# A change to a kernel

A Trainium2 kernel in raw Bass. Each change is traced through the code before it is run; then its result is given, and at the end why.

## The inputs

The reference program's inputs, by name, type and shape:

~~~text
L0_attn_a_x: float32 [8, 256, 128]
L0_attn_a_Wq: float32 [128, 128]
L0_attn_a_Wk: float32 [128, 128]
L0_attn_a_Wv: float32 [128, 128]
L0_attn_a_Wo: float32 [128, 128]
L0_attn_b_w_qkv: float32 [128, 3072]
L0_attn_b_w_out: float32 [1024, 128]
L0_ffn_gate_w: float32 [8, 128]
L0_ffn_gate_b: float32 [8]
L0_ffn_w1: float32 [8, 256, 128]
L0_ffn_b1: float32 [8, 256]
L0_ffn_w3: float32 [8, 256, 128]
L0_ffn_b3: float32 [8, 256]
L0_ffn_w2: float32 [8, 128, 128]
L0_ffn_b2: float32 [8, 128]
L0_ffn_sw1: float32 [256, 128]
L0_ffn_sb1: float32 [256]
L0_ffn_sw3: float32 [256, 128]
L0_ffn_sb3: float32 [256]
L0_ffn_sw2: float32 [128, 128]
L0_ffn_sb2: float32 [128]
L1_attn_a_W_Q: float32 [128, 128]
L1_attn_a_W_K: float32 [128, 128]
L1_attn_a_W_V: float32 [128, 128]
L1_attn_a_W_O: float32 [128, 128]
L1_attn_b_W_up: float32 [128, 256]
L1_attn_b_b_up: float32 [256]
L1_attn_b_conv_w: float32 [128, 3]
L1_attn_b_conv_b: float32 [128]
L1_attn_b_W_delta: float32 [128, 128]
L1_attn_b_b_delta: float32 [128]
L1_attn_b_W_B: float32 [128, 64]
L1_attn_b_b_B: float32 [64]
L1_attn_b_W_C: float32 [128, 64]
L1_attn_b_b_C: float32 [64]
L1_attn_b_A_log: float32 [128, 64]
L1_attn_b_D_skip: float32 [128]
L1_attn_b_W_down: float32 [128, 128]
L1_attn_b_b_down: float32 [128]
L1_ffn_gate_w: float32 [32, 128]
L1_ffn_w_gate_up: float32 [32, 128, 128]
L1_ffn_w_down: float32 [32, 64, 128]
L1_ffn_shared_w_gate_up: float32 [128, 128]
L1_ffn_shared_w_down: float32 [64, 128]
~~~

## The kernel

This version passes the check below. Parts that the changes do not touch are left out, as marked.

~~~python
from contextlib import ExitStack
import concourse.bass as bass
from concourse import mybir
LAYERS = 8
PASSES = 4
ALU = mybir.AluOpType
ACT = mybir.ActivationFunctionType
AX_X = mybir.AxisListType.X
F32 = mybir.dt.float32
BF16 = mybir.dt.bfloat16
F32R = mybir.dt.float32r
P = 128
T = 512
NT = T // P
L = 256
NB = T // L
H = 16
DA = 8
DB = 64
# ... lines 20 to 23 left out
WARM = {"first": 4, "squares": 1, "norm": 6, "features": 10, "rotary": 12, "conv": 8, "parts": 24, "residual": 3}
# ... lines 25 to 31 left out
def tables():
    const = layout([("mean", P), ("centre", P), ("ident", P), ("trib", 3 * P), ("cosq", L), ("sinq", L),
                    ("cosk", L), ("sink", L), ("keep", T), ("heads", P), ("hot", 2 * P), ("rows", 4), ("eps", 1),
                    ("seg0", NT * E0), ("seg1", NT * E1)])
    half = layout([("sel0", (E0 + 1) * P), ("sel1", (E1 // 2) * P), ("pick", 16 * P), ("lower", P), ("ones", P),
                   ("identb", P)])
    groups = [
        layout([("wq", P), ("wk", P)] + [(f"{w}{e}", P) for w in ("wv", "wo") for e in range(DA)]),
        layout([("gate", E0), ("gate_b", E0), ("b1g", 9), ("b1l", 9), ("b3g", 9), ("b3l", 9), ("b2", P)]
               + [(f"w2{e}", P) for e in range(E0 + 1)]),
        layout([("wqkv", 3 * H * DB), ("wout", H * DB)]),
        layout([("wq", P), ("wqf", P), ("wk", P), ("wkf", P), ("wv", P), ("wo", P)]),
# ... lines 44 to 50 stand in the diff
def up_tables():
    return [layout([(f"{w}{e}", P) for e in range(E0 + 1) for w in ("w1g", "w3g", "w1l", "w3l")]),
            layout([(f"{w}{p}", P) for p in range(E1 // 2) for w in ("g", "u")])]
class Core:
    def __init__(self, nc, ctx, const_in, half_in, weights_in, up_in):
        self.nc, self.ctx = nc, ctx
        self.const_in, self.half_in, self.weights_in, self.up_in = const_in, half_in, weights_in, up_in
        self.const_at, self.half_at, self.group_at = tables()
        sb = self.sb
# ... lines 60 to 71 left out
        self.bank = [self.banks[:, i, :] for i in range(8)]
# ... lines 73 to 79 left out
    def sb(self, name, shape, dt=F32):
        return self.ctx.enter_context(self.nc.sbuf_tensor(name, shape, dt))
# ... lines 82 to 87 left out
    def load_tables(self, sp):
        sp.dma_start(self.half[:], self.half_in).then_inc(self.half_loaded, 16)
        sp.dma_start(self.weights[0][:], self.weights_in[0]).then_inc(self.w_loaded[0], 16)
        sp.dma_start(self.up_whole[0][:], self.up_in[0]).then_inc(self.up_loaded[0], 16)
        for g in range(1, 6):
            sp.dma_start(self.weights[g][:], self.weights_in[g]).then_inc(self.w_loaded[g], 16)
# ... lines 94 to 96 left out
    def h(self, name):
        at, width = self.half_at[0][name]
        return self.half[:, at:at + width]
    def w(self, g, name):
        at, width = self.group_at[g][0][name]
        return self.weights[g][:, at:at + width]
# ... lines 103 to 105 left out
    def semaphores(self, layer, names):
        self.older.close()
        self.older, self.newer = self.newer, self.ctx.enter_context(ExitStack())
        return {n: self.newer.enter_context(self.nc.semaphore(f"{layer}_{n}")) for n in names}
# ... lines 110 to 114 left out
def runs(nums):
    found = []
    for n in nums:
        if found and found[-1].stop == n:
            found[-1] = range(found[-1].start, n + 1)
        else:
            found.append(range(n, n + 1))
# ... lines 122 to 124 left out
    def link(ins):
        count[0] += 1
        ins.then_inc(sem, 1)
        engine.wait_ge(sem, count[0])
# ... lines 129 to 132 left out
def halves():
    return [slice(b * L, (b + 1) * L) for b in range(NB)]
def keep_clock(k, pe, n, bank=5):
    for _ in range(n):
        pe.matmul(k.bank[bank][:], k.h("identb"), k.half[:, 0:512], start=True, stop=True)
def norm_tensor(k, pe, s, p):
    for n, cols in enumerate(halves()):
        pe.matmul(k.bank[6 + n][:, 0:L], k.c("centre"), k.x[:, p, cols], start=True, stop=True).then_inc(s["n_cent"], 1)
    keep_clock(k, pe, WARM["squares"])
    for n, cols in enumerate(halves()):
        pe.wait_ge(s["n_sq"], n + 1)
        pe.matmul(k.bank[6 + n][:, L:2 * L], k.c("mean"), k.sq[:, cols], start=True, stop=True).then_inc(s["n_var"], 1)
    keep_clock(k, pe, WARM["norm"])
    pe.wait_ge(s["n_out"], NB)
def norm_scalar(k, act, s, then):
    for n, cols in enumerate(halves()):
        act.wait_ge(s["n_cent"], n + 1)
        act.activation(k.sq[:, cols], k.bank[6 + n][:, 0:L], ACT.Square).then_inc(s["n_sq"], 1)
    for n, cols in enumerate(halves()):
        act.wait_ge(s["n_var"], n + 1)
        act.activation(k.sq[:, cols], k.bank[6 + n][:, L:2 * L], ACT.Ln, bias=k.c("eps")).then_inc(s["n_ln"], 1)
        act.wait_ge(s["n_ln"], n + 1)
        act.activation(k.sq[:, cols], k.sq[:, cols], ACT.Exp, scale=-0.5).then_inc(s["n_rstd"], 1)
    if then is not None:
        act.preload_act_table_set(then)
def norm_vector(k, dve, s):
    for n, cols in enumerate(halves()):
        dve.wait_ge(s["n_rstd"], n + 1)
        dve.tensor_tensor(k.xn[:, 0, cols], k.bank[6 + n][:, 0:L], k.sq[:, cols], ALU.mult).then_inc(s["n_out"], 1)
    dve.wait_ge(s["n_out"], NB)
def turn_in(k, x_in):
    nc = k.nc
    s = k.semaphores("turn_in", ["turned", "copied"])
    with ExitStack() as ctx:
# ... lines 167 to 169 left out
        def _(sp):
            k.zero_stale(sp, s)
            for p in range(PASSES):
                sp.dma_start(tok[:, p], x_in[p].rearrange("(j p) d -> p j d", p=P)).then_inc(k.tokens[p], 16)
                if p == 0:
                    sp.dma_start(k.const[:], k.const_in).then_inc(k.loaded, 16)
            k.load_tables(sp)
# ... lines 177 to 193 left out
def turn_out(k, x_out):
    nc = k.nc
    s = k.semaphores("turn_out", ["turned", "copied", "stored"])
    with ExitStack() as ctx:
# ... lines 198 to 200 left out
        def _(sp):
            k.zero_stale(sp, s)
            for p in range(PASSES):
                sp.wait_ge(s["copied"], p + 1)
                sp.dma_start(x_out[p].rearrange("(j p) d -> p j d", p=P), tok[:, p]).then_inc(s["stored"], 16)
            sp.wait_ge(s["stored"], 16 * PASSES)
# ... lines 207 to 217 left out
def cut_weights(k, n):
# ... lines 219 to 221 left out
    s = k.semaphores(f"cut{n}", ["high"])
    with nc.Block(no_gpsimd_drain=True) as block:
        @block.sync
        def _(sp):
            k.zero_stale(sp, s)
        @block.scalar
        def _(act):
            act.wait_ge(k.up_loaded[n], 16)
            for cols in cuts:
                act.activation(k.up_high[n][:, cols], k.up_whole[n][:, cols], ACT.Copy).then_inc(s["high"], 1)
# ... lines 232 to 242 left out
def rotary_attention(k, n, p):
    nc = k.nc
    G, layer, tag = 3, "rot", f"{n}p{p}"
    s = k.semaphores(f"attend{p % 2}", ATTEND)
# ... lines 247 to 249 left out
    with ExitStack() as ctx:
        def sb(name, shape, dt=F32):
            return ctx.enter_context(nc.sbuf_tensor(f"{layer}_{name}{tag}", shape, dt))
# ... lines 253 to 265 left out
        def _(sp):
            k.zero_stale(sp, s)
        @block.tensor
        def _(pe):
# ... lines 270 to 281 left out
            def scores(i):
# ... lines 283 to 286 left out
                for m in range(2):
                    j = 2 * jj + m
                    r = slice(32 * j, 32 * j + 32)
                    t0, o = b * L, k.bank[2 * (i % 2) + m]
                    pe.matmul(o[:, 0:P], q[r, t0:t0 + P], km[r, c, t0:t0 + P], start=True, stop=True)
                    ins = pe.matmul(o[:, P:P + L], q[r, t0 + P:t0 + L], km[r, c, t0:t0 + L],
# ... lines 293 to 309 left out
            def weigh(i):
                b, c, jj = stages[i]
                pe.wait_ge(s["pt"], i + 1)
                for m in range(2):
# ... lines 314 to 316 left out
                    pe.matmul(k.bank[6][:, b * L:(b + 1) * L], v(2 * b), p[:, 0:L], start=first, stop=False,
                              skip_group_check=True)
                    ins = pe.matmul(k.bank[6][:, b * L + P:(b + 1) * L], v(2 * b + 1), p[:, L:L + P],
# ... lines 320 to 339 left out
        def _(act):
# ... lines 341 to 344 left out
            act.activation(by_head, k.bank[4][:].rearrange("p (t h e) -> p t h e", t=NT, h=H),
                           ACT.Copy).then_inc(s["vcopy"], 1)
            for i in range(NS):
                b, c, jj = stages[i]
                act.wait_ge(s["probs_in"], i + 1)
                for m in range(2):
                    for t, cols in enumerate((slice(0, P), slice(P, 3 * P))):
                        head = 4 * (2 * jj + m) + c
                        ins = act.activation(pin[:, i % 2, m, cols], pin[:, i % 2, m, cols], ACT.Exp,
                                             bias=low[:, i % 2, 2 * m + t:2 * m + t + 1], scale=-1.0,
# ... lines 355 to 357 left out
            act.activation(t2[:], k.bank[7][:], ACT.Copy).then_inc(s["wide_t"], 1)
        @block.vector
        def _(dve):
# ... lines 361 to 364 left out
            for o, a, f, cos, sin in rope:
                dve.wait_ge(s["proj"], f + 1)
                table = lambda name: spread(k.c(name), [P, NB, L], 1)
                two = lambda ap: ap.rearrange("p (b t) -> p b t", b=NB)
                link(dve.tensor_tensor(two(t1[:]), two(k.bank[a][:]), table(cos), ALU.mult))
                link(dve.tensor_tensor(two(t2[:]), two(k.bank[f][:]), table(sin), ALU.mult))
                link(dve.tensor_tensor(o[:], t1[:], t2[:], ALU.add))
# ... lines 372 to 376 left out
            for i in range(NS + 1):
                if i < NS:
# ... lines 379 to 381 left out
                    for m in range(2):
                        for t, cols in enumerate((slice(0, P), slice(P, 3 * P))):
                            ins = dve.tensor_tensor_reduce(
                                pin[:, i % 2, m, cols], k.bank[2 * (i % 2) + m][:, cols],
                                k.c("trib")[:, cols], 1.0, 3e38, ALU.add, ALU.min,
# ... lines 387 to 401 left out
            dve.tensor_tensor(k.x[:, p, :], k.x[:, p, :], k.bank[0][:], ALU.add).then_inc(s["done"], 1)
# ... lines 403 to 415 left out
def prepare_scalar(k, act, s, p, n):
    if n == 0:
# ... lines 418 to 421 left out
        act.activation(k.xc[:], k.bank[7][:], ACT.Copy).then_inc(s["n_copy"], 1)
    if n == 1:
        act.wait_ge(s["n_var"], p + 1)
        act.activation(k.sq[:], k.bank[7][:], ACT.Ln, bias=k.c("eps")).then_inc(s["n_ln"], 1)
        act.wait_ge(s["n_ln"], p + 1)
        act.activation(k.sq[:], k.sq[:], ACT.Exp, scale=-0.5).then_inc(s["n_rstd"], 1)
# ... lines 428 to 430 left out
def cut_scalar(k, act, s, p, x_high):
    act.wait_ge(s["n_out"], p + 1)
    act.activation(x_high[:, p % 2, :], k.xn[:, p % 2, :], ACT.Copy).then_inc(s["x_high"], 1)
# ... lines 434 to 441 left out
        ins = pe.matmul(k.bank[7][:, j * experts:(j + 1) * experts], k.xn[:, p % 2, j * P:(j + 1) * P],
                        k.w(g, "gate"), start=True, stop=True)
# ... lines 444 to 458 left out
        ins = pe.transpose(turned[0:rows, j * P:(j + 1) * P], split[:, j, :], k.h("identb"))
# ... lines 460 to 463 left out
def route_vector(k, dve, s, link, buf, p, n, experts, choices, bias, seg, cap):
# ... lines 465 to 505 left out
    if n == 4:
# ... lines 507 to 513 left out
        link(dve.tensor_tensor(buf["rest"][:], buf["cw"][:], part(0), ALU.subtract))
        link(dve.tensor_copy(part(1), buf["rest"][:]))
        link(dve.tensor_tensor(buf["rest"][:], buf["rest"][:], part(1), ALU.subtract))
        dve.tensor_copy(part(2), buf["rest"][:]).then_inc(s["r_split"], 1)
# ... lines 518 to 533 left out
def linear_attention(k, tag):
    nc = k.nc
    G, N = 0, DA
    ALL = PASSES * N
    width, step = k.up_at[0][1], 4 * P
    cuts = [slice(at, at + step) for at in range(0, width, step)]
    s = k.semaphores("lin", ["q", "k", "links", "q_low", "k_low", "feat", "ksum", "prod", "den", "floor", "inv", "qn",
                             "v", "kv", "state", "weighted", "y", "done", "keep", "up_high", "up_low"] + PREP)
    w = lambda name: k.w(G, name)
    with ExitStack() as ctx:
        def sb(name, shape, dt=F32):
            return ctx.enter_context(nc.sbuf_tensor(f"lin_{name}", shape, dt))
# ... lines 546 to 608 left out
        def _(act):
            link = chained(act, s["links"])
            act.wait_ge(k.loaded, 16)
            for p in range(PASSES):
# ... lines 613 to 618 left out
                act.activation(q_low[:], q_low[:], ACT.Exp, scale=-1.0).then_inc(s["q_low"], 1)
                act.wait_ge(s["k"], p + 1)
                link(act.activation(k_low[:], k.bank[4][:], ACT.Relu, scale=-1.0))
                act.activation(k_low[:], k_low[:], ACT.Exp, scale=-1.0).then_inc(s["k_low"], 1)
                if p == 0:
                    act.wait_ge(k.up_loaded[0], 16)
                    for cols in cuts:
                        act.activation(k.up_high[0][:, cols], k.up_whole[0][:, cols], ACT.Copy).then_inc(s["up_high"], 1)
# ... lines 627 to 657 left out
        def _(dve):
            dve.wait_ge(k.loaded, 16)
            def ahead(p, n):
                if p == PASSES:
                    return
                if n == 3:
# ... lines 664 to 666 left out
                    dve.scalar_tensor_tensor(q[:], k.bank[3][:], 0.0, q_low[:], ALU.max, ALU.add).then_inc(s["feat"], 1)
# ... lines 668 to 679 left out
            def residual(p):
                dve.wait_ge(s["y"], N * (p + 1))
                dve.tensor_tensor(k.x[:, p, :], k.x[:, p, :], k.bank[6][:], ALU.add).then_inc(s["done"], 1)
# ... lines 683 to 699 left out
def biased_ffn(k, tag):
    nc = k.nc
    G, N, W = 1, E0 + 1, E0 + 1
    CW = (4, 6)
    ALL = PASSES * N
    s = k.semaphores("ffn0", ["dve", "h", "cw", "h1", "h3", "gate", "linear", "tanh", "act", "down",
                              "cw_turned", "cw_rows", "summed", "done"] + PREP + ROUTE)
    w = lambda name: k.w(G, name)
    with ExitStack() as ctx:
        def sb(name, shape, dt=F32):
            return ctx.enter_context(nc.sbuf_tensor(f"ffn0_{name}{tag}", shape, dt))
# ... lines 711 to 792 left out
        def _(act):
            act.wait_ge(k.loaded, 16)
            act.wait_ge(k.w_loaded[G], 16)
            def first(g, c):
# ... lines 797 to 800 left out
                act.activation(s1[c][:, g % 2, :], k.bank[2 * c][:], ACT.Identity,
                               bias=w("b1" + "gl"[c])[:, e:e + 1]).then_inc(s["h1"], 1)
            def ahead(p, e):
# ... lines 804 to 815 left out
                if e == 8:
                    act.wait_ge(s["cw_turned"], p + 1)
                    act.activation(cwr[0:W, p % 2, :], k.bank[7][0:W, :], ACT.Copy).then_inc(s["cw_rows"], 1)
# ... lines 819 to 823 left out
            for g in range(ALL):
# ... lines 825 to 829 left out
                act.wait_ge(s["gate"], g + 1)
                if g >= 2:
                    act.wait_ge(s["act"], g - 1)
                act.activation(th[:, g % 2, :], hg[:, g % 2, :], ACT.Tanh, scale=ALPHA / 2).then_inc(s["tanh"], 1)
# ... lines 834 to 836 left out
        def _(pool):
# ... lines 838 to 844 left out
            for g in range(ALL):
                pool.wait_ge(s["h3"], 2 * g + 1)
                pool.tensor_scalar(hg[:, g % 2, :], hg[:, g % 2, :], LIMIT, -BIG, ALU.min, ALU.max) \
                    .then_inc(s["gate"], 1)
# ... lines 849 to 853 left out
        def _(dve):
# ... lines 855 to 858 left out
            def hidden(g):
                e = g % N
                for c, h in enumerate((hg, hl)):
                    dve.wait_ge(s["h1"], 2 * g + c + 1)
                    dve.wait_ge(s["h"], 4 * g + 2 * c + 2)
                    dve.scalar_tensor_tensor(h[:, g % 2, :], k.bank[2 * c + 1][:], w("b3" + "gl"[c])[:, e:e + 1],
                                             s1[c][:, g % 2, :], ALU.add, ALU.mult).then_inc(s["h3"], 1)
# ... lines 866 to 882 left out
            def residual(p):
                dve.wait_ge(s["summed"], p + 1)
                dve.tensor_tensor(k.x[:, p, :], k.x[:, p, :], k.bank[5][:], ALU.add).then_inc(s["done"], 1)
# ... lines 886 to 908 left out
def wide_attention(k, tag):
    nc = k.nc
    G, HP = 2, H // 2
    NS = HP * NB
    ALL = PASSES * NS
    RING = 3
    s = k.semaphores("wide", ["proj", "moved", "v", "v_in", "scores", "max", "probs", "rden", "scaled", "turned",
# ... lines 916 to 919 left out
    with ExitStack() as ctx:
        def sb(name, shape, dt=F32):
            return ctx.enter_context(nc.sbuf_tensor(f"wide_{name}", shape, dt))
# ... lines 923 to 933 left out
        def _(pe):
# ... lines 935 to 965 left out
            def scores(i):
# ... lines 967 to 973 left out
                for t in range(2):
                    for m in range(2):
                        rows = slice(64 * m, 64 * m + 64)
                        ins = pe.matmul(k.bank[2 * (i % 2) + m][:, t * L:(t + 1) * L],
                                        q[rows, r, b * L + t * P:b * L + (t + 1) * P],
                                        kk[rows, r, b * L:(b + 1) * L], start=True, stop=True)
                ins.then_inc(s["scores"], 1)
            def turn(i):
# ... lines 982 to 984 left out
                for m in range(2):
                    for key in range(2):
                        for t in range(2):
                            ins = pe.transpose(k.bank[4 + m][:, key * L + t * P:key * L + (t + 1) * P],
                                               pin[:, i % RING, m, t * L + key * P:t * L + (key + 1) * P], k.c("ident"))
                ins.then_inc(s["turned"], 1)
            def weigh(i):
# ... lines 992 to 998 left out
                for key in range(2):
                    for m in range(2):
                        ins = pe.matmul(k.bank[6][64 * m:64 * m + 64, b * L:(b + 1) * L], va[:, 2 * b + key, 2 * g + m, :],
                                        pt[:, i % 2, m, key * L:(key + 1) * L], start=(key == 0), stop=(key == 1))
# ... lines 1003 to 1018 left out
            for i in range(ALL + 2):
# ... lines 1020 to 1027 left out
                elif i >= 2:
# ... lines 1029 to 1044 left out
        def _(act):
            act.wait_ge(k.loaded, 16)
            def move(n):
# ... lines 1048 to 1051 left out
                act.activation(part[:, r, :], k.bank[7][:], ACT.Copy,
                               scale=float(DB) ** -0.5 if n % 2 == 0 else 1.0).then_inc(s["moved"], 1)
# ... lines 1054 to 1057 left out
            for i in range(ALL + 2):
# ... lines 1059 to 1061 left out
                if i < ALL:
# ... lines 1063 to 1065 left out
                    for m in range(2):
                        for t in range(2):
                            cols, n = slice(t * L, (t + 1) * L), 2 * m + t
                            ins = act.activation(pin[:, i % RING, m, cols], k.bank[2 * (i % 2) + m][:, cols], ACT.Exp,
                                                 bias=low[:, i % RING, n:n + 1],
# ... lines 1071 to 1076 left out
                if i >= 2 and i % 2 == 1:
# ... lines 1078 to 1081 left out
                    act.activation(ot[:, pair % HP, :], k.bank[6][:], ACT.Copy).then_inc(s["ot"], 1)
        @block.gpsimd
        def _(pool):
            prepare_gpsimd(k, pool, s, 0)
            for i in range(ALL):
                pool.wait_ge(s["rden"], i + 1)
                for m in range(2):
                    for t in range(2):
                        n, part = 2 * m + t, pin[:, i % RING, m, t * L:(t + 1) * L]
# ... lines 1091 to 1095 left out
        def _(dve):
# ... lines 1097 to 1104 left out
            def residual(p):
                dve.wait_ge(s["y"], p + 1)
                dve.tensor_tensor(k.x[:, p, :], k.x[:, p, :], k.bank[6][:], ALU.add).then_inc(s["done"], 1)
# ... lines 1108 to 1112 left out
            for i in range(ALL + 2):
# ... lines 1114 to 1122 left out
                if i < ALL:
                    dve.wait_ge(s["scores"], i + 1)
                    dve.tensor_reduce(low[:, i % RING, :],
                                      k.banks[:, 2 * (i % 2):2 * (i % 2) + 2, :].rearrange("p m (t c) -> p (m t) c", c=L),
# ... lines 1127 to 1134 left out
def capped_ffn(k, tag):
    nc = k.nc
    G, N = 4, E1 // 2 + 1
    CW = (4, 6)
    RING = 5
    ALL = PASSES * N
    which = int(tag) // 7
    s = k.semaphores("ffn1", ["dve", "g", "u", "cw", "tanh", "g_read", "u_read", "act", "down", "done"] + PREP + ROUTE)
    w = lambda name: k.w(G, name)
    rows_of = lambda n: 64 if n == 0 else P
    with ExitStack() as ctx:
        def sb(name, shape, dt=F32):
            return ctx.enter_context(nc.sbuf_tensor(f"ffn1_{name}{tag}", shape, dt))
# ... lines 1148 to 1152 left out
        def _(sp):
            k.zero_stale(sp, s)
# ... lines 1155 to 1228 left out
        def _(act):
# ... lines 1230 to 1245 left out
            for g in range(ALL):
# ... lines 1247 to 1250 left out
                act.activation(th[0:rows, i, :], k.bank[i][0:rows, :], ACT.Tanh, scale=0.5).then_inc(s["tanh"], 1)
# ... lines 1252 to 1261 left out
        def _(dve):
            link = chained(dve, s["dve"])
            dve.wait_ge(k.loaded, 16)
            def hidden(g):
# ... lines 1266 to 1268 left out
                dve.scalar_tensor_tensor(o[rows], th[rows, i, :], 1.0, k.bank[i][rows, :], ALU.add, ALU.mult) \
# ... lines 1270 to 1304 left out
            def residual(p):
                dve.wait_ge(s["down"], (p + 1) * N)
                dve.tensor_tensor(k.x[:, p, :], k.x[:, p, :], k.bank[5][:], ALU.add).then_inc(s["done"], 1)
# ... lines 1308 to 1324 left out
                    residual(g // N - 1)
                ahead(g // N + 1, g % N)
            residual(PASSES - 1)
def state_space(k, tag):
    nc = k.nc
    G, NP = 5, 64
# ... lines 1331 to 1337 stand in the diff
    with ExitStack() as ctx:
# ... lines 1339 to 1353 stand in the diff
        def spot(i):
            return i % NP // 16, i % 16
        @block.sync
        def _(sp):
            k.zero_stale(sp, s)
# ... lines 1359 to 1365 stand in the diff
                            .then_inc(s[f"packed{g}"], 16)
        @block.tensor
        def _(pe):
            pe.wait_ge(k.loaded, 16)
            pe.wait_ge(k.half_loaded, 16)
            pe.wait_ge(k.w_loaded[G], 16)
            def ahead(p, n):
# ... lines 1373 to 1379 left out
                    prepare_tensor(k, pe, s, p, 0)
                if n == 10:
                    prepare_tensor(k, pe, s, p, 1)
                if n == 15:
                    pe.wait_ge(s["n_out"], p + 1)
                    pe.matmul(k.bank[7][:], w("left"), k.xn[:, p % 2, :], start=True, stop=True).then_inc(s["left"], 1)
# ... lines 1386 to 1394 stand in the diff
                    pe.matmul(k.bank[7][:], w("wb"), xs[:, p % 2, :], start=True, stop=True).then_inc(s["b"], 1)
# ... lines 1396 to 1413 stand in the diff
                if i % NP == 0 and p >= 1:
                    pe.wait_ge(s["gated"], p)
                row = 32 * g + c
                pe.matmul(k.bank[5][:], k.c("hot")[:, P - row:2 * P - row], hc[:, i % HOLD, :],
                          start=(i % NP == 0), stop=(i % NP == NP - 1)).then_inc(s["red"], 1)
            def project(p):
                pe.wait_ge(s["gated"], p + 1)
                if p + 1 < PASSES:
                    pe.wait_ge(s["c_in"], p + 2)
# ... lines 1423 to 1435 stand in the diff
                    project(i // NP - 1)
                if i < ALL:
                    ahead(i // NP + 1, i % NP)
            project(PASSES - 1)
            keep_clock(k, pe, WARM["residual"], bank=3)
        @block.scalar
        def _(act):
# ... lines 1443 to 1446 left out
            def ahead(p, n):
# ... lines 1448 to 1450 left out
                    prepare_scalar(k, act, s, p, 0)
                if n == 11:
                    prepare_scalar(k, act, s, p, 1)
                if n == 16:
                    act.wait_ge(s["left"], p + 1)
                    act.activation(left[:, :, 2:L + 2], two(k.bank[7]), ACT.Identity, bias=w("b_left")) \
# ... lines 1457 to 1469 stand in the diff
                    act.activation(z[:], k.bank[7][:], ACT.Identity, bias=w("b_delta")).then_inc(s["z"], 1)
                if n == 29:
                    act.wait_ge(s["z"], p + 1)
                    act.wait_ge(s["x"], p + 1)
                    link(act.activation(e[:], z[:], ACT.Abs))
                    act.activation(e[:], e[:], ACT.Exp, scale=-1.0).then_inc(s["e"], 1)
                if n == 31:
                    act.wait_ge(s["b"], p + 1)
                    act.activation(bm[:, p % 2, :], k.bank[7][:], ACT.Identity, bias=w("b_b")).then_inc(s["b_in"], 1)
                if n == 34:
                    act.wait_ge(s["c"], p + 1)
                    act.activation(cm[:, p % 2, :], k.bank[7][:], ACT.Identity, bias=w("b_c")).then_inc(s["c_in"], 1)
# ... lines 1482 to 1484 left out
                if n in (39, 40):
                    v = n - 39
                    act.wait_ge(s["ready"], 2 * p + v + 1)
                    if p >= 1:
                        for g in range(4):
                            act.wait_ge(s[f"packed{g}"], 16 * 3 * p)
                    act.activation(parts[:, v, 0, :], (delta, dx)[v][:], ACT.Copy).then_inc(s["split"], 1)
                if n in (43, 44, 47, 48):
                    part, v = (n - 39) // 4, (n - 39) % 4
                    act.wait_ge(s["rest"], 4 * p + 2 * (part - 1) + v + 1)
                    act.activation(parts[:, v, part, :], rest[:, v, :], ACT.Copy).then_inc(s["split"], 1)
            for n in range(NP):
# ... lines 1497 to 1503 stand in the diff
        @block.gpsimd
        def _(pool):
            def ahead(p, n):
                if p == PASSES:
                    return
                if n == 12:
                    prepare_gpsimd(k, pool, s, p)
                if n in (41, 42, 45, 46):
                    part, v = (n - 41) // 4, (n - 41) % 2
                    whole = (delta, dx)[v][:] if part == 0 else rest[:, v, :]
                    pool.wait_ge(s["split"], 6 * p + 2 * part + v + 1)
                    pool.tensor_tensor(rest[:, v, :], whole, parts[:, v, part, :], ALU.subtract).then_inc(s["rest"], 1)
            for n in range(NP):
                ahead(0, n)
            for i in range(ALL):
                pool.wait_ge(s["h"], i + 1)
                if i >= HOLD:
                    pool.wait_ge(s["red"], i - HOLD + 1)
                if i % NP == 0:
# ... lines 1523 to 1528 stand in the diff
            link = chained(dve, s["dve"])
            dve.wait_ge(k.loaded, 16)
            dve.wait_ge(k.w_loaded[G], 16)
            dve.wait_ge(s["a"], 1)
            dve.tensor_scalar(k.a_neg[:], k.a_neg[:], -1.0, None, ALU.mult).then_inc(s["a"], 1)
            link(dve.memset(left[:, :, 0:2], 0.0))
            for n in DELTA:
# ... lines 1536 to 1562 stand in the diff
                    dve.tensor_scalar(u[:], e[:], 1.0, None, ALU.add).then_inc(s["u"], 1)
                if n == 32:
                    dve.wait_ge(s["u"], p + 1)
                    link(dve.scalar_tensor_tensor(fix[:], u[:], 1.0, e[:], ALU.subtract, ALU.subtract))
                if n == 36:
                    dve.wait_ge(s["ln"], p + 1)
                    link(dve.tensor_tensor(fix[:], ln[:], fix[:], ALU.subtract))
                if n == 37:
                    dve.scalar_tensor_tensor(delta[:], z[:], 0.0, fix[:], ALU.max, ALU.add).then_inc(s["ready"], 1)
                if n == 38:
                    dve.wait_ge(s["ready"], 2 * p + 1)
                    dve.tensor_tensor(dx[:], delta[:], xs[:, p % 2, :], ALU.mult).then_inc(s["ready"], 1)
            def finish(p):
                dve.wait_ge(s["red"], NP * (p + 1))
                link(dve.scalar_tensor_tensor(y[:], xs[:, p % 2, :], w("skip"), k.bank[5][:], ALU.mult, ALU.add))
                dve.scalar_tensor_tensor(gated[:], y[:], 0.5, gate[:, p % 2, :], ALU.mult, ALU.mult) \
                    .then_inc(s["gated"], 1)
            def residual(p):
                dve.wait_ge(s["down"], p + 1)
                dve.scalar_tensor_tensor(k.x[:, p, :], k.bank[7][:], w("b_down"), k.x[:, p, :], ALU.add, ALU.add) \
                    .then_inc(s["done"], 1)
# ... lines 1584 to 1591 stand in the diff
                        dve.wait_ge(s["h"], i - AHEAD + 1)
                    dve.tensor_tensor(dbx[:, i % AHEAD, :], k.bank[DELTA_X[i % AHEAD]][:], bm[:, i // NP % 2, :], ALU.mult) \
# ... lines 1594 to 1604 stand in the diff
                        finish(i // NP - 1)
                    if i >= NP and i % NP == HOLD + 2:
                        residual(i // NP - 1)
                    ahead(i // NP + 1, i % NP)
            finish(PASSES - 1)
            residual(PASSES - 1)
def hybrid_kernel(nc, x_in, const_in, half_in, weights_in, up_in, x_out):
    with ExitStack() as ctx:
# ... lines 1613 to 1622 left out
        with ExitStack() as second:
            k.hold_up(second, 1)
            with ExitStack() as early:
                k.hold_whole(early, 1)
                with nc.Block(no_gpsimd_drain=True) as block:
                    @block.sync
                    def _(sp):
                        sp.dma_start(k.up_whole[1][:], k.up_in[1]).then_inc(k.up_loaded[1], 16)
# ... lines 1631 to 1642 left out
def kernel(**inputs):
# ... lines 1644 to 1651 left out
    def put(packed, where, name, a, rows=slice(0, P)):
        at, width = where[name]
        packed[rows, at:at + width] = a
# ... lines 1655 to 1664 left out
    angle = (np.arange(L, dtype=f32)[None, :] * theta[pair][:, None]).astype(f32)
    sign = np.where(idx % DA < DA // 2, -1.0, 1.0)[:, None]
    scale = -1.0 / np.sqrt(np.float64(DA))
    cos, sin = np.cos(angle.astype(np.float64)), np.sin(angle.astype(np.float64)) * sign
    put(const, const_at[0], "cosq", cos * scale)
    put(const, const_at[0], "sinq", sin * scale)
# ... lines 1671 to 1678 left out
    put(const, const_at[0], "keep", (np.arange(T) % L != 0)[None, :])
# ... lines 1680 to 1694 left out
    for c in range(16):
# ... lines 1696 to 1699 left out
        at = half_at[0]["pick"][0] + c * P
# ... lines 1701 to 1710 left out
    def lay(g, name, a):
        at, width = group_at[g][0][name]
        packs[g][:a.shape[0], at:at + width] = a
    for name, key in (("wq", "Wq"), ("wk", "Wk")):
        lay(0, name, v[f"L0_attn_a_{key}"].T)
    for e in range(DA):
        lay(0, f"wv{e}", v["L0_attn_a_Wv"][idx // DA * DA + e].T)
        lay(0, f"wo{e}", v["L0_attn_a_Wo"].T[idx // DA * DA + e])
    lay(1, "gate", v["L0_ffn_gate_w"].T)
    lay(1, "gate_b", np.broadcast_to(v["L0_ffn_gate_b"], (P, E0)))
    lay(1, "b2", np.concatenate([v["L0_ffn_b2"], v["L0_ffn_sb2"][None]], 0))
# ... lines 1722 to 1726 left out
    for name, b in (("b1", b1), ("b3", b3)):
        lay(1, name + "g", b[:, 0::2].T)
        lay(1, name + "l", b[:, 1::2].T)
    for e in range(E0 + 1):
# ... lines 1731 to 1733 left out
        lay(1, f"w2{e}", w2[e].T)
    lay(2, "wqkv", v["L0_attn_b_w_qkv"])
    lay(2, "wout", v["L0_attn_b_w_out"].reshape(8, P, P).transpose(1, 0, 2).reshape(P, 8 * P))
    flip = (idx // DA) * DA + (idx % DA + DA // 2) % DA
    for name, key in (("wq", "W_Q"), ("wk", "W_K"), ("wv", "W_V"), ("wo", "W_O")):
        lay(3, name, v[f"L1_attn_a_{key}"].T)
    lay(3, "wqf", v["L1_attn_a_W_Q"][flip].T)
    lay(3, "wkf", v["L1_attn_a_W_K"][flip].T)
    gu, dn = v["L1_ffn_w_gate_up"], v["L1_ffn_w_down"]
    lay(4, "gate", v["L1_ffn_gate_w"].T)
    lay(4, "sg", v["L1_ffn_shared_w_gate_up"][:, :64])
    lay(4, "su", v["L1_ffn_shared_w_gate_up"][:, 64:])
    lay(4, "sd", v["L1_ffn_shared_w_down"])
    for p in range(E1 // 2):
        lay_up(1, f"g{p}", np.concatenate([gu[2 * p][:, :64], gu[2 * p + 1][:, :64]], 1))
        lay_up(1, f"u{p}", np.concatenate([gu[2 * p][:, 64:], gu[2 * p + 1][:, 64:]], 1))
        lay(4, f"d{p}", np.concatenate([dn[2 * p], dn[2 * p + 1]], 0))
    m = {key[len("L1_attn_b_"):]: a for key, a in v.items() if key.startswith("L1_attn_b_")}
    lay(5, "left", m["W_up"][:, :P])
    lay(5, "right", m["W_up"][:, P:])
    lay(5, "delta", m["W_delta"])
    lay(5, "wb", np.concatenate([m["W_B"], m["W_B"]], 1))
    lay(5, "wc", np.concatenate([m["W_C"], m["W_C"]], 1))
# ... lines 1757 to 1763 stand in the diff
    lay(5, "b_c", np.concatenate([m["b_C"], m["b_C"]], 0)[:, None])
    lay(5, "skip", m["D_skip"][:, None])
    lay(5, "b_down", m["b_down"][:, None])
    lay(5, "a_log", m["A_log"].reshape(4, 2, 16, 64).transpose(1, 3, 0, 2).reshape(P, 64))
    x = v["L0_attn_a_x"]
    passes = x.shape[0] // NB
# ... lines 1770 to 1780 left out
~~~

## The check

Each version is built for the chip and then run in the instruction-level simulator with its race detector on. The run must end, and the outputs must be finite and agree with the reference within bounds. A version can fail by a data race, a semaphore race, a deadlock, NaN or inf, wrong values, a read of memory that it has not written, or a refusal by the build. The simulator fills memory that was never written with NaN and refuses most reads of bytes that still belong to an earlier tile.

## Change 1, to the kernel above

~~~diff
--- before.py
+++ after.py
@@ -44,7 +44,7 @@
         layout([("gate", E1), ("sg", 64), ("su", 64), ("sd", P)]
                + [(f"d{p}", P) for p in range(E1 // 2)]),
         layout([("left", P), ("right", P), ("delta", P), ("wb", P), ("wc", P), ("down", P), ("b_left", 1),
-                ("b_right", 1), ("conv_w", 3), ("conv_b", 1), ("b_delta", 1), ("b_b", 1), ("b_c", 1),
+                ("b_right", 1), ("conv0", P), ("conv1", P), ("conv2", P), ("conv_b", 1), ("b_delta", 1), ("b_b", 1), ("b_c", 1),
                 ("skip", 1), ("b_down", 1), ("a_log", 64)]),
     ]
     return const, half, groups
@@ -1331,7 +1331,12 @@
     AHEAD, HOLD = 3, 4
     DELTA, DELTA_X = (0, 1, 4), (2, 3, 6)
     ALL = PASSES * NP
-    s = k.semaphores("ssm", ["left", "left_in", "right", "right_in", "tanh_r", "conv", "tanh_c", "x", "delta", "z", "e", "u",
+    by_pool = lambda i: i % NP % 5 == 4
+    pooled = [0]
+    for i in range(ALL):
+        pooled.append(pooled[-1] + by_pool(i))
+    before = [i for i in range(ALL) if by_pool(i)]
+    s = k.semaphores("ssm", ["halved", "bx", "dx_in", "pdbx", "conv_in", "left", "left_in", "right", "right_in", "tanh_r", "conv", "tanh_c", "x", "delta", "z", "e", "u",
                              "ln", "b", "b_in", "c", "c_in", "gate", "ready", "rest", "split", "packed0", "packed1", "packed2", "packed3",
                              "bc", "a", "da", "dbx", "h", "hc", "red", "gated", "down", "dve", "acts", "resets", "done"] + PREP)
     w = lambda name: k.w(G, name)
@@ -1339,15 +1344,19 @@
         def sb(name, shape, dt=F32):
             return ctx.enter_context(nc.sbuf_tensor(f"ssm_{name}{tag}", shape, dt))
         left = sb("left", [P, NB, L + 2])
-        right, gate = sb("right", [P, T]), sb("gate", [P, 2, T])
-        conv, tc, xs = sb("conv", [P, T]), sb("tc", [P, T]), sb("xs", [P, 2, T])
+        rest = sb("rest", [P, 2, T])
+        right, tc = rest[:, 0, :], rest[:, 1, :]
+        gate = sb("gate", [P, 2, T])
+        conv, xs = sb("conv", [P, T]), sb("xs", [P, 2, T])
         z, e, u, ln, fix = (sb(name, [P, T]) for name in ("z", "e", "u", "ln", "fix"))
-        delta, dx, rest = sb("delta", [P, T]), sb("dx", [P, T]), sb("rest", [P, 2, T])
+        delta, dx = sb("delta", [P, T]), sb("dx", [P, T])
         parts = sb("parts", [P, 2, 3, T], BF16)
         packed = sb("packed", [P, 2, 2, 4, T], BF16)
         bm, cm = sb("bm", [P, 2, T]), sb("cm", [P, 2, T])
-        y, gated = sb("y", [P, T]), sb("gated", [P, T])
+        y, gated = u, fix
         dbx = sb("dbx", [P, AHEAD, T])
+        dxs, pdbx = sb("dxs", [P, 2, T]), sb("pdbx", [P, 2, T])
+        half_b = sb("half_b", [P, 1])
         h, hc = sb("h", [P, HOLD, T]), sb("hc", [P, HOLD, T])
         block = ctx.enter_context(nc.Block(no_gpsimd_drain=True))
         two = lambda ap: ap.rearrange("p (b t) -> p b t", b=NB)
@@ -1359,7 +1368,8 @@
             for p in range(PASSES):
                 sp.wait_ge(s["split"], 6 * (p + 1))
                 if p >= 2:
-                    sp.wait_ge(s["bc"], 2 * NP * (p - 1))
+                    sp.wait_ge(s["bc"], NP * (p - 1))
+                    sp.wait_ge(s["bx"], NP * (p - 1))
                 for g in range(4):
                     for part in range(3):
                         sp.dma_start(packed[32 * part:32 * part + 32, p % 2, :, g, :], parts[32 * g:32 * g + 32, :, part, :]) \
@@ -1386,9 +1396,16 @@
                 if n == 17:
                     pe.wait_ge(s["left_in"], p + 1)
                     pe.matmul(k.bank[7][:], w("right"), k.xn[:, p % 2, :], start=True, stop=True).then_inc(s["right"], 1)
+                if n == 19:
+                    pe.wait_ge(s["right_in"], p + 1)
+                    pe.wait_ge(s["resets"], 1)
+                    for tap in range(3):
+                        ins = pe.matmul(two(k.bank[7]), w(f"conv{tap}"), left[:, :, tap:L + tap],
+                                        start=(tap == 0), stop=(tap == 2))
+                    ins.then_inc(s["conv"], 1)
                 if n == 27:
                     pe.wait_ge(s["x"], p + 1)
-                    pe.wait_ge(s["right_in"], p + 1)
+                    pe.wait_ge(s["conv_in"], p + 1)
                     pe.matmul(k.bank[7][:], w("delta"), xs[:, p % 2, :], start=True, stop=True).then_inc(s["delta"], 1)
                 if n == 30:
                     pe.wait_ge(s["z"], p + 1)
@@ -1396,18 +1413,24 @@
                 if n == 33:
                     pe.wait_ge(s["b_in"], p + 1)
                     pe.matmul(k.bank[7][:], w("wc"), xs[:, p % 2, :], start=True, stop=True).then_inc(s["c"], 1)
-            def spread_rows(i):
+            def spread_delta(i):
                 (g, c), p = spot(i), i // NP
                 if c == 0:
                     pe.wait_ge(s[f"packed{g}"], 16 * 3 * (p + 1))
                 if i >= AHEAD:
                     pe.wait_ge(s["h"], i - AHEAD + 1)
-                pick = k.h("pick")[0:96, c * P:(c + 1) * P]
-                pe.matmul(two(k.bank[DELTA[i % AHEAD]])[:, :, 1:], pick, two(packed[0:96, p % 2, 0, g, :])[:, :, 1:],
-                          start=True, stop=True) \
-                    .then_inc(s["bc"], 1)
-                pe.matmul(k.bank[DELTA_X[i % AHEAD]][:], pick, packed[0:96, p % 2, 1, g, :], start=True, stop=True) \
-                    .then_inc(s["bc"], 1)
+                pe.matmul(two(k.bank[DELTA[i % AHEAD]])[:, :, 1:], k.h("pick")[0:96, c * P:(c + 1) * P],
+                          two(packed[0:96, p % 2, 0, g, :])[:, :, 1:], start=True, stop=True).then_inc(s["bc"], 1)
+            def spread_dx(i):
+                (g, c), p = spot(i), i // NP
+                if c == 0:
+                    pe.wait_ge(s[f"packed{g}"], 16 * 3 * (p + 1))
+                if i >= AHEAD and by_pool(i - AHEAD):
+                    pe.wait_ge(s["dx_in"], pooled[i - AHEAD + 1])
+                elif i >= AHEAD:
+                    pe.wait_ge(s["dbx"], i - AHEAD + 1 - pooled[i - AHEAD + 1])
+                pe.matmul(k.bank[DELTA_X[i % AHEAD]][:], k.h("pick")[0:96, c * P:(c + 1) * P],
+                          packed[0:96, p % 2, 1, g, :], start=True, stop=True).then_inc(s["bx"], 1)
             def reduce(i):
                 (g, c), p = spot(i), i // NP
                 pe.wait_ge(s["hc"], i + 1)
@@ -1423,13 +1446,15 @@
                 pe.matmul(k.bank[7][:], w("down"), gated[:], start=True, stop=True).then_inc(s["down"], 1)
             for n in range(NP):
                 ahead(0, n)
-                if n in (7, 10, 17, 27):
+                if n in (7, 10, 17, 19):
                     keep_clock(k, pe, WARM["first"])
             keep_clock(k, pe, WARM["parts"])
-            pe.wait_ge(s["resets"], 1)
+            spread_dx(0)
             for i in range(ALL + HOLD):
+                if i + 1 < ALL:
+                    spread_dx(i + 1)
                 if i < ALL:
-                    spread_rows(i)
+                    spread_delta(i)
                 if i >= HOLD:
                     reduce(i - HOLD)
                 if i >= NP + HOLD and i % NP == HOLD:
@@ -1457,13 +1482,17 @@
                         .then_inc(s["left_in"], 1)
                 if n == 18:
                     act.wait_ge(s["right"], p + 1)
-                    act.activation(right[:], k.bank[7][:], ACT.Identity, bias=w("b_right")).then_inc(s["right_in"], 1)
+                    act.activation(right, k.bank[7][:], ACT.Identity, bias=w("b_right")).then_inc(s["right_in"], 1)
+                if n == 20:
+                    act.wait_ge(s["conv"], p + 1)
+                    act.wait_ge(s["halved"], 1)
+                    act.activation(conv[:], k.bank[7][:], ACT.Identity, bias=half_b[:], scale=0.5).then_inc(s["conv_in"], 1)
                 if n == 21:
                     act.preload_act_table_set("exp_and_others")
                     act.wait_ge(s["right_in"], p + 1)
-                    act.activation(gate[:, p % 2, :], right[:], ACT.Tanh, scale=0.5).then_inc(s["tanh_r"], 1)
-                    act.wait_ge(s["conv"], p + 1)
-                    act.activation(tc[:], conv[:], ACT.Tanh, scale=0.5).then_inc(s["tanh_c"], 1)
+                    act.activation(gate[:, p % 2, :], right, ACT.Tanh, scale=0.5).then_inc(s["tanh_r"], 1)
+                    act.wait_ge(s["conv_in"], p + 1)
+                    act.activation(tc, conv[:], ACT.Tanh).then_inc(s["tanh_c"], 1)
                     act.preload_act_table_set("natural_log_exp_and_others")
                 if n == 28:
                     act.wait_ge(s["delta"], p + 1)
@@ -1497,7 +1526,13 @@
                 ahead(0, n)
             act.wait_ge(s["a"], 2)
             for i in range(ALL):
-                act.wait_ge(s["bc"], 2 * i + 1)
+                if i + 1 < ALL and by_pool(i + 1):
+                    m = pooled[i + 1]
+                    act.wait_ge(s["bx"], i + 2)
+                    if m >= 2:
+                        act.wait_ge(s["pdbx"], m - 1)
+                    act.activation(dxs[:, m % 2, :], k.bank[DELTA_X[(i + 1) % AHEAD]][:], ACT.Copy).then_inc(s["dx_in"], 1)
+                act.wait_ge(s["bc"], i + 1)
                 spot_i = two(k.bank[DELTA[i % AHEAD]])[:, :, 1:]
                 act.activation(spot_i, spot_i, ACT.Exp, scale=k.a_neg[:, i % NP:i % NP + 1]).then_inc(s["da"], 1)
                 ahead(i // NP + 1, i % NP)
@@ -1523,6 +1558,15 @@
                     pool.wait_ge(s["c_in"], i // NP + 1)
                 pool.tensor_tensor(hc[:, i % HOLD, :], h[:, i % HOLD, :], cm[:, i // NP % 2, :], ALU.mult) \
                     .then_inc(s["hc"], 1)
+                j = i + AHEAD + 1
+                if j < ALL and by_pool(j):
+                    m = pooled[j]
+                    pool.wait_ge(s["dx_in"], m + 1)
+                    pool.wait_ge(s["b_in"], j // NP + 1)
+                    if m >= 2:
+                        pool.wait_ge(s["h"], before[m - 2] + 1)
+                    pool.tensor_tensor(pdbx[:, m % 2, :], dxs[:, m % 2, :], bm[:, j // NP % 2, :], ALU.mult) \
+                        .then_inc(s["pdbx"], 1)
                 ahead(i // NP + 1, i % NP)
         @block.vector
         def _(dve):
@@ -1536,27 +1580,16 @@
                 ins = dve.memset(two(k.bank[n])[:, :, 0:1], 0.0)
             ins.then_inc(s["resets"], 1)
             dve.wait_ge(s["resets"], 1)
-            taps = w("conv_w")
+            dve.tensor_scalar(half_b[:], w("conv_b"), 0.5, None, ALU.mult).then_inc(s["halved"], 1)
             def ahead(p, n):
                 if p == PASSES:
                     return
-                if n == 17:
-                    dve.wait_ge(s["left_in"], p + 1)
-                    link(dve.tensor_scalar(two(conv[:]), left[:, :, 0:L], taps[:, 0:1], w("conv_b"), ALU.mult, ALU.add))
-                if n == 18:
-                    link(dve.scalar_tensor_tensor(two(conv[:]), left[:, :, 1:L + 1], taps[:, 1:2], two(conv[:]),
-                                                  ALU.mult, ALU.add))
-                if n == 19:
-                    dve.scalar_tensor_tensor(two(conv[:]), left[:, :, 2:L + 2], taps[:, 2:3], two(conv[:]),
-                                             ALU.mult, ALU.add).then_inc(s["conv"], 1)
                 if n == 23:
                     dve.wait_ge(s["tanh_c"], p + 1)
-                    link(dve.scalar_tensor_tensor(conv[:], tc[:], 1.0, conv[:], ALU.add, ALU.mult))
-                if n == 24:
-                    dve.tensor_scalar(xs[:, p % 2, :], conv[:], 0.5, None, ALU.mult).then_inc(s["x"], 1)
+                    dve.scalar_tensor_tensor(xs[:, p % 2, :], tc, 1.0, conv[:], ALU.add, ALU.mult).then_inc(s["x"], 1)
                 if n == 25:
                     dve.wait_ge(s["tanh_r"], p + 1)
-                    dve.scalar_tensor_tensor(gate[:, p % 2, :], gate[:, p % 2, :], 1.0, right[:], ALU.add, ALU.mult) \
+                    dve.scalar_tensor_tensor(gate[:, p % 2, :], gate[:, p % 2, :], 1.0, right, ALU.add, ALU.mult) \
                         .then_inc(s["gate"], 1)
                 if n == 31:
                     dve.wait_ge(s["e"], p + 1)
@@ -1584,8 +1617,8 @@
             for n in range(NP):
                 ahead(0, n)
             for i in range(ALL + 1):
-                if i < ALL:
-                    dve.wait_ge(s["bc"], 2 * i + 2)
+                if i < ALL and not by_pool(i):
+                    dve.wait_ge(s["bx"], i + 1)
                     if i % NP == 0:
                         dve.wait_ge(s["b_in"], i // NP + 1)
                     if i >= AHEAD:
@@ -1594,11 +1627,15 @@
                         .then_inc(s["dbx"], 1)
                 if i >= 1:
                     n = i - 1
-                    dve.wait_ge(s["dbx"], n + 1)
+                    if by_pool(n):
+                        dve.wait_ge(s["pdbx"], pooled[n + 1])
+                    else:
+                        dve.wait_ge(s["dbx"], n + 1 - pooled[n + 1])
                     dve.wait_ge(s["da"], n + 1)
+                    product = pdbx[:, pooled[n] % 2, :] if by_pool(n) else dbx[:, n % AHEAD, :]
                     if n >= HOLD:
                         dve.wait_ge(s["hc"], n - HOLD + 1)
-                    dve.tensor_tensor_scan(h[:, n % HOLD, :], k.bank[DELTA[n % AHEAD]][:], dbx[:, n % AHEAD, :], 0.0,
+                    dve.tensor_tensor_scan(h[:, n % HOLD, :], k.bank[DELTA[n % AHEAD]][:], product, 0.0,
                                            ALU.mult, ALU.add).then_inc(s["h"], 1)
                 if i < ALL:
                     if i >= NP and i % NP == HOLD - 1:
@@ -1757,7 +1794,8 @@
     lay(5, "down", m["W_down"])
     lay(5, "b_left", m["b_up"][:P, None])
     lay(5, "b_right", m["b_up"][P:, None])
-    lay(5, "conv_w", m["conv_w"])
+    for tap in range(3):
+        lay(5, f"conv{tap}", np.diag(m["conv_w"][:, tap]))
     lay(5, "conv_b", m["conv_b"][:, None])
     lay(5, "b_delta", m["b_delta"][:, None])
     lay(5, "b_b", np.concatenate([m["b_B"], m["b_B"]], 0)[:, None])
~~~

### Trace

1. Hunks in order.
- `tables()`: `conv_w` (3 columns) becomes `conv0..2` (3 x 128).
- Head of `state_space`: `by_pool`, `pooled`, `before`; new semaphores `halved, bx, dx_in, pdbx, conv_in`.
- Buffers: `right, tc` become views of `rest`; `y, gated = u, fix`; new `dxs`, `pdbx`, `half_b`.
- sync: wait on `bc` split into `bc` and `bx`.
- PE `ahead`: convolution as three matmuls into bank 7 at n=19.
- PE: `spread_rows` split into `spread_delta` (banks 0,1,4) and `spread_dx` (banks 2,3,6, one trip earlier).
- ACT: n=20 evacuates bank 7 to `conv`; the loop copies `dxs` out of PSUM for pooled steps.
- GpSimd: multiplies `pdbx` for `j = i + AHEAD + 1`.
- DVE: convolution removed; `dbx` only for steps not pooled; the scan picks `product`.
- Host: diagonal matrices for the taps.

2. Space. Removed: `right`, `tc`, `y`, `gated`, 4 x 2048 B per partition. Added: `dxs` and `pdbx`, 2 x 4096 B; `half_b`; and 381 x 4 = 1524 B of weights. Net growth is about 1.5 KiB. The whole total cannot be formed from the printed lines.

3. Do the convolution values hold? `np.diag(conv_w[:, tap])` as stationary scales each channel, and `left[:, :, tap:L + tap]` is 2 x 256 = 512 columns, one bank. The first tap has `start`, the last `stop`. ACT writes 0.5*raw + `half_b`, with `half_b` = 0.5*conv_b. Tanh of that, then `(tc + 1) * conv`, equals the old chain with its final 0.5. Values agree.

4. Is bank 7 ordered around n=19? PE waits `right_in` p+1 (ACT has read bank 7) and `resets` 1, which DVE raises after the linked memset of `left[:, :, 0:2]`. `left_in` was waited for at n=17. PE rewrites bank 7 at n=27 after `conv_in` p+1, so the ACT read is done. `half_b` is written before `halved`. Closed.

5. Can `right`/`tc` overlap `rest` in time? The pool's first write of `rest` at n=41 waits `split`, from ACT n=39, which waits `ready` from DVE n=37, behind the reads of `tc` (n=23) and `right` (n=25). In the other direction, ACT reads `rest` at n=47, 48, then itself writes `right` at n=18 of the next pass; the chain `split`, `packed`, `bc` lies between. Closed.

6. Can `y`/`gated` clobber `u`/`fix`? DVE writes them in `finish(p-1)` early in pass p; `u` was last read by ACT for `ln`, which DVE waited for at n=36. PE reads `gated` in `project`, which raises `down`; DVE waits `down` in `residual` at `i % NP == 6`, and writes `fix` again at n=32. Closed.

7. Slots and counts of the pooled steps. Pooled: 4, 9, ..., 59 in each pass, 12 each. For j=4: `m = pooled[4]` = 0 on ACT, pool and DVE alike. `spread_dx(7)` reuses bank 3, last holding step 4, and waits `dx_in >= pooled[5]` = 1. `spread_dx(4)` waits `dbx >= 2 - 0` = 2. `spread_dx(9)` waits `dbx >= 7 - pooled[7]` = 6, which is steps 0..3, 5, 6. Slot `dxs[m % 2]` is rewritten after `pdbx >= m - 1`, and `pdbx[m % 2]` after `h >= before[m-2] + 1`. The pool reads only SBUF, which it must, since GpSimd has no PSUM access. Counts are right.

8. Does the first early pool wait progress? The pool at i=0 issues hc(0), then waits `dx_in >= 1`, raised by ACT at i=3. ACT i=3 needs `bx >= 5` from PE trip 3, which needs `dbx` 2 only. The pool being held at i=0 leaves hc(0) done; DVE h(0)..h(3) need no `hc`. It progresses. The pool at i=5 (j=9) waits for ACT i=8, which needs PE trip 8, h(4) and dbx(6); h(4) needs hc(0) and pdbx 1. It progresses.

9. So the pool at trip i depends on ACT reaching trip i+3. Does ACT, between those trips, wait for pool work that stands after the pool's wait? ACT's `ahead` waits on `rest`: at n=43, 44, 47, 48 it waits `rest >= 4 * p + 2 * (part - 1) + v + 1`. The pool raises `rest` in its `ahead` at n=41, 42, 45, 46, and `ahead(i // NP + 1, i % NP)` is the last statement of the pool's trip, after the new `pdbx` block.

10. Run it in the loop at pass 0 with ahead p=1.
- Pool i=40: j=44 is pooled; it waits `dx_in` 9, raised by ACT at the head of trip 43, before ACT's n=43 wait. It passes.
- Pool i=41, 42: j=45, 46, not pooled; `rest` becomes 5 and 6. ACT n=43 and n=44 wait 5 and 6 and pass.
- Pool i=45: j=49, and 49 % 5 == 4, so pooled; `m = pooled[49]` = 9 (steps 4..44). It waits `dx_in >= 10`.
- The tenth `dx_in` is the copy for step 49, which ACT issues when `i + 1 == 49`, so at trip 48.
- ACT trip 47 ends with `ahead(1, 47)`: part = 8 // 4 = 2, v = 8 % 4 = 0, so it waits `rest >= 4 + 2 + 0 + 1` = 7.
- The seventh `rest` is the pool's n=45 subtraction, in `ahead(1, 45)` of trip 45, behind its `dx_in >= 10`.

ACT at trip 47 waits for the pool's trip 45; the pool's trip 45 waits for ACT's trip 48.

11. Can another increment free it? `dx_in` is raised only in ACT's loop; by trip 47 the copies were for steps 4..44, nine. `rest` is raised only by the pool: 4 in the prelude for p=0 and 2 at n=41, 42, so 6. Both engines run their streams in order, so neither can step over its wait. The prelude itself is free of this, because `for n in range(NP): ahead(0, n)` contains no `pdbx` block, and the old pool loop had no wait ahead of ACT. The cycle is closed.

12. The other places (banks, aliases, weights) show no earlier fault. The cycle in step 10 holds on every schedule, and comes in the first pass of `state_space`. The forecast is a hang: ACT on `rest` 7, the pool on `dx_in` 10, then PE and DVE behind them. The residual doubt is only the unformed space total.

Verdict before the run: it deadlocks (chance of passing: 3 in 100).

### Result

The version deadlocked.

~~~text
DeadlockException: Deadlock detected!
simulate(): machine quiescent with 41 timeline(s) still parked — deadlock:
  core 0 I-13704: parked on SemWait { wait: SyncWait { sync_type: semaphore, id: 209, ant_name: Some("ssm_split"), wait_mode: sem_ge_imm, wait_value: Some(12), wait_reg: None }, receive_overhead_ns: 0 }
  core 0 I-14133: parked on SemWait { wait: SyncWait { sync_type: semaphore, id: 219, ant_name: Some("ssm_hc"), wait_mode: sem_ge_imm, wait_value: Some(47), wait_reg: None }, receive_overhead_ns: 29 }
  core 0 I-15678: parked on SemWait { wait: SyncWait { sync_type: semaphore, id: 208, ant_name: Some("ssm_rest"), wait_mode: sem_ge_imm, wait_value: Some(7), wait_reg: None }, receive_overhead_ns: 8 }
~~~

## Trying a fix

Step 10 found it: `ssm_rest` 7 is ACT's wait at trip 47. `ssm_split` 12 is sync's next pass, `ssm_hc` 47 is `reduce(46)`; both follow from it. The pool's `dx_in` 10 is not among the three lines printed. Its `ahead` must precede the `pdbx` block.

~~~diff
--- before.py
+++ after.py
@@ -1559,4 +1559,5 @@
                 pool.tensor_tensor(hc[:, i % HOLD, :], h[:, i % HOLD, :], cm[:, i // NP % 2, :], ALU.mult) \
                     .then_inc(s["hc"], 1)
+                ahead(i // NP + 1, i % NP)
                 j = i + AHEAD + 1
                 if j < ALL and by_pool(j):
@@ -1568,5 +1569,4 @@
                     pool.tensor_tensor(pdbx[:, m % 2, :], dxs[:, m % 2, :], bm[:, j // NP % 2, :], ALU.mult) \
                         .then_inc(s["pdbx"], 1)
-                ahead(i // NP + 1, i % NP)
         @block.vector
         def _(dve):
~~~

At trip 45 the pool now raises `rest` 7, needing only `split` from ACT's trip 43, before it waits for `dx_in` 10. ACT's trip 48 issues that copy before its own wait for `rest` 8. Only at trip 45 and its like in later passes does a `pdbx` block meet work in `ahead`, so no other order or count changes. No memory is added. A race or value fault that the hang hid remains the main risk. Chance of passing: 86 in 100.

The patched version passed the check.

The run confirms that issuing `ahead` before the block ends the hang and that no race or value fault stood behind it in the simulator; the patched version was not run on a chip. It cures the fault and keeps the whole change. It gives up only the product's place before `ahead`'s subtraction at trip 45 and its like in later passes. Moving `ahead` is one cure, so the "must" above is too strict: with `j = i + AHEAD` the block for step 49 would stand in trip 46, after `rest` 7 is raised in trip 45 (not run). The "needing only" above counts the wait inside `ahead`. The head of trip 45 also waits for `h` 46, which needs `da` 46 from ACT's trip 45, and that comes before ACT's wait at trip 47.

## Why change 1 failed

The rule comes from the code: an engine meets its waits in program order, so a wait holds back each increment issued after it. Before the change the pool's loop waited for `h`, `red` and `c_in`, none of which needed a later ACT trip, so `ahead` could stand last. A chip would hang too (not run): the Trainium skill names an unsatisfiable set of semaphore waits as a cause of hangs.

The trace in hindsight. The forecast of a hang was right. Steps 10 and 11 decided it and hold: one gives the cycle, the other rules out any other increment. Step 6 rests partly on left-out lines, since ACT's read of `u` for `ln` is not printed. The pass of the patched version settles the space doubt of step 2 for the build, and shows no fault in that run from the aliases of steps 5 and 6.

To carry over. When a wait on an engine running ahead is put into a loop body, list the increments issued after it, later in the same trip and in the trips that follow, and check that the other engine does not wait for one of them before its own awaited increment.
